# A change to a kernel

A Trainium2 kernel in Tile. Each change is traced through the code before it is run; then its result is given, and at the end why.

## The inputs

From the reference program:

~~~python
kernel_name = 'mk_recurrent_d2_jaxref_r8_93f330'
~~~

The reference program's inputs, by name, type and shape:

~~~text
L0_attn_x: float32 [32, 256, 128]
L0_attn_ln1_g: float32 [2, 128]
L0_attn_ln1_b: float32 [2, 128]
L0_attn_ln2_g: float32 [2, 128]
L0_attn_ln2_b: float32 [2, 128]
L0_attn_wq: float32 [2, 128, 128]
L0_attn_bq: float32 [2, 128]
L0_attn_wk: float32 [2, 128, 128]
L0_attn_bk: float32 [2, 128]
L0_attn_wv: float32 [2, 128, 128]
L0_attn_bv: float32 [2, 128]
L0_attn_wo: float32 [2, 128, 128]
L0_attn_w1: float32 [2, 128, 512]
L0_attn_b1: float32 [2, 512]
L0_attn_w2: float32 [2, 512, 128]
L0_ffn_router_w: float32 [64, 128]
L0_ffn_w_gate: float32 [64, 128, 96]
L0_ffn_w_up: float32 [64, 128, 96]
L0_ffn_w_down: float32 [64, 96, 128]
L0_ffn_ws_gate_up: float32 [128, 192]
L0_ffn_ws_down: float32 [96, 128]
L1_attn_Wq: float32 [128, 128]
L1_attn_bq: float32 [128]
L1_attn_Wk: float32 [2, 128, 128]
L1_attn_bk: float32 [2, 128]
L1_attn_Wv: float32 [2, 128, 128]
L1_attn_bv: float32 [2, 128]
L1_attn_Wo: float32 [128, 128]
L1_attn_bo: float32 [128]
L1_attn_ln_g: float32 [128]
L1_attn_ln_b: float32 [128]
L1_ffn_gate_w: float32 [128, 32]
L1_ffn_shared_gate_w: float32 [128, 256]
L1_ffn_shared_up_w: float32 [128, 256]
L1_ffn_shared_down_w: float32 [256, 128]
L1_ffn_routed_gate_w: float32 [32, 128, 256]
L1_ffn_routed_up_w: float32 [32, 128, 256]
L1_ffn_routed_down_w: float32 [32, 256, 128]
~~~

## The kernel

This version passes the check below. Parts that the changes do not touch are left out, as marked.

~~~python
from contextlib import ExitStack
import concourse.bass as bass
import concourse.tile as tile
from concourse import mybir
from concourse._compat import with_exitstack
F32 = mybir.dt.float32
I32 = mybir.dt.int32
U32 = mybir.dt.uint32
AF = mybir.ActivationFunctionType
ALU = mybir.AluOpType
AX = mybir.AxisListType
PSUM = bass.MemoryType.PSUM
DRAM = bass.MemoryType.DRAM
P = 128
BATCH, SEQ, D = 32, 256, 128
T = BATCH * SEQ
NT = T // P
GT = 4
NG = NT // GT
GW = GT * P
LAYERS, HEADS, DPH, FF0 = 2, 2, 64, 512
E0, K0, C0, F0 = 64, 8, 64, 96
E1, F1 = 32, 256
H1, D1, O1 = 16, 8, 2
S1 = 96
EPS = 1e-5
HALF = T // 2
CONSTS = {"ident": P, "tri": P, "bmask": P, "bones": H1, "rotq": SEQ, "rotk": SEQ}
SMALL0 = {
    "attn": LAYERS * 4 * D, "w1": LAYERS * FF0, "w2": LAYERS * FF0, "g1": LAYERS, "b1": LAYERS,
    "g2": LAYERS, "b2": LAYERS, "bq": LAYERS, "bk": LAYERS, "bv": LAYERS, "fb": LAYERS * 4,
    "router": E0, "sgu": 2 * F0,
}
SMALL1 = {
    "wq": D, "wkv": 4 * D, "wo": D, "bq": 1, "lg": 1, "lb": 1, "router": E1,
    "sg": F1, "su": F1, "sd": F1,
}
def columns(sizes):
    at, out = 0, {}
    for name, n in sizes.items():
        out[name] = (at, at + n)
        at += n
    return out, at
@with_exitstack
def recurrent_kernel(ctx: ExitStack, tc: tile.TileContext, x, consts, small0, wsd, wgu, wd, small1, bias1, wr, out):
    nc = tc.nc
    vec, act, pool, pe, sp = nc.vector, nc.scalar, nc.gpsimd, nc.tensor, nc.sync
    def bcast(ap, axis, n):
        ap = ap.unsqueeze(axis)
        return ap.broadcast_to([n if i == axis else s for i, s in enumerate(ap.shape)])
    keep = ctx.enter_context(tc.tile_pool(name="keep", bufs=1))
    dram = ctx.enter_context(tc.tile_pool(name="dram", bufs=1, space=DRAM))
    psum = ctx.enter_context(tc.tile_pool(name="psum", bufs=4, space=PSUM))
    def bank(tag="mm", bufs=2):
        return psum.tile([P, GW], F32, tag=tag, name=f"ps_{tag}", bufs=bufs)
    tab0 = dram.tile([T + P, D + E0], F32, name="tab0")
    moe0 = dram.tile([T + P, D], F32, name="moe0")
    xslot = dram.tile([S1 * P, D], F32, name="xslot")
    yslot = dram.tile([S1 * P, D], F32, name="yslot")
    def rows(ap, g):
        return ap[g * GW : (g + 1) * GW].rearrange("(t p) d -> p t d", p=P)
    s_all = keep.tile([P, NT, D], F32, name="s_all")
    cc, n_cc = columns(CONSTS)
    con = keep.tile([P, n_cc], F32, name="con")
    sp.dma_start(con, consts)
    def const(name):
        return con[:, cc[name][0] : cc[name][1]]
    ident = const("ident")
    zero = keep.tile([P, GW], F32, name="zero")
    pool.memset(zero, 0.0)
    half = keep.tile([P, 1], F32, name="half")
    vec.memset(half, 0.5)
    power = keep.tile([P, GT], F32, name="power")
    vec.memset(power, -0.5)
    flat = xslot.rearrange("(p a b) d -> p a (b d)", p=P, b=GW // D)
    sp.dma_start(flat, bcast(zero, 1, S1 * D // GW))
    sp.dma_start(tab0[T:], zero[:, : D + E0])
    sp.dma_start(moe0[T:], zero[:, :D])
    def normed(wk, src, dst):
        st = wk.tile([P, GT, 6], F32, name="bn_st")
        mv = wk.tile([P, GT, 2], F32, name="bn_mv", bufs=3)
        rs = wk.tile([P, 2, GT], F32, name="bn_rs", bufs=3)
        for j in range(GT):
            vec.bn_stats(st[:, j], src[:, j])
            vec.bn_aggr(mv[:, j], st[:, j])
        pool.tensor_scalar(rs[:, 0], mv[:, :, 1], 1.0, EPS, ALU.mult, ALU.add)
        pool.tensor_tensor(rs[:, 0], rs[:, 0], power, ALU.pow)
        pool.tensor_scalar(rs[:, 1], mv[:, :, 0], -1.0, 0.0, ALU.mult, ALU.add)
        for j in range(GT):
            pool.tensor_scalar(dst[:, j], src[:, j], rs[:, 1, j : j + 1], rs[:, 0, j : j + 1], ALU.add, ALU.mult)
    def transposed(src):
        ps = bank("tr", 2)
        for j in range(GT):
            pe.transpose(ps[:, j * P : (j + 1) * P], src[:, j], ident)
        return ps
    with ExitStack() as c0:
        w0 = c0.enter_context(tc.tile_pool(name="w0", bufs=1))
        wk = c0.enter_context(tc.tile_pool(name="wk0", bufs=2))
        s0, n_s0 = columns(SMALL0)
        sw = w0.tile([P, n_s0], F32, name="sw0")
        sp.dma_start(sw, small0)
        sd = w0.tile([F0, D], F32, name="sd0")
        sp.dma_start(sd, wsd)
        def par(name, at=0, n=None):
            a, b = s0[name]
            return sw[:, a + at : b if n is None else a + at + n]
        key = w0.tile([P, HALF], F32, name="key")
        fold = w0.tile([P, LAYERS, 7], F32, name="fold")
        for l in range(LAYERS):
            ps = bank()
            for i in range(7):
                w = par("attn", (4 * l + i) * D, D) if i < 3 else par("w1", l * FF0 + (i - 3) * P, P)
                pe.matmul(ps[:, i : i + 1], w, par(("b1", "b2")[i >= 3], l, 1), start=True, stop=True)
            for i, name in enumerate(("bq", "bk", "bv")):
                vec.tensor_tensor(fold[:, l, i : i + 1], ps[:, i : i + 1], par(name, l, 1), ALU.add)
            vec.tensor_tensor(fold[:, l, 3:], ps[:, 3:7], par("fb", 4 * l, 4), ALU.add)
            vec.tensor_scalar(fold[:, l, 3:], fold[:, l, 3:], 1.702, None, ALU.mult)
            vec.tensor_scalar(par("attn", 4 * l * D, 3 * D), par("attn", 4 * l * D, 3 * D), par("g1", l, 1), None, ALU.mult)
            vec.tensor_scalar(par("w1", l * FF0, FF0), par("w1", l * FF0, FF0), par("g2", l, 1), None, ALU.mult)
        vec.tensor_scalar(par("w2"), par("w2"), 1.0 / 1.702, None, ALU.mult)
        def after(ins, earlier):
            for e in earlier:
                tc.add_manual_dep(ins.ins, e.ins.name, order, reason="by function table")
        order = mybir.DependencyInfo(mybir.DependencyClass.NoSync, mybir.DependencyReason.DATA)
        iot = w0.tile([P, GW], F32, name="iot")
        pool.iota(iot, [[-1, GW]], base=GW, channel_multiplier=0, allow_small_or_imprecise_dtypes=True)
        ciota = w0.tile([E0, C0], F32, name="ciota")
        pool.iota(ciota, [[1, C0]], base=0, channel_multiplier=0, allow_small_or_imprecise_dtypes=True)
        half_of = NG // 2
        sel = None
        for q in range(NG):
            g = q // 2 + q % 2 * half_of
            tl = slice(g * GT, (g + 1) * GT)
            xn = s_all[:, tl]
            xi = wk.tile([P, GT, D], F32, tag="z", name="x_in", bufs=4)
            sp.dma_start(xi, rows(x, g))
            normed(wk, xi, xn)
            sp.dma_start(rows(tab0, g)[:, :, :D], xn)
            ps = transposed(xn)
            xt = wk.tile([P, GW], F32, tag="xt", name="xt", bufs=4)
            act.copy(xt, ps)
            lg = bank()
            for j in range(GT):
                pe.matmul(lg[:, j * E0 : (j + 1) * E0], xt[:, j * P : (j + 1) * P], par("router"), start=True, stop=True)
            lg3 = lg[:, : GT * E0].rearrange("p (t e) -> p t e", e=E0)
            nm = wk.tile([P, GT], F32, name="r_nm")
            vec.tensor_reduce(nm, lg3, AX.X, ALU.max, negate=True)
            ex = wk.tile([P, GT, E0], F32, name="r_ex")
            rep = wk.tile([P, GT, E0], F32, name="r_rep")
            m8 = wk.tile([P, GT, K0], F32, name="r_m8")
            for j in range(GT):
                act.activation(ex[:, j], lg3[:, j], AF.Exp, bias=nm[:, j : j + 1])
                vec.max(m8[:, j], ex[:, j])
                vec.match_replace(out=rep[:, j], in_to_replace=m8[:, j], in_values=ex[:, j], imm_value=-1.0)
            den = wk.tile([P, GT], F32, name="r_den")
            vec.tensor_reduce(den, m8, AX.X, ALU.add)
            vec.reciprocal(den, den)
            if g < half_of:
                sel = wk.tile([P, GT, 2, E0], F32, name="sel")
            pick = sel[:, :, g // half_of]
            vec.tensor_scalar(pick, rep, 0.0, None, ALU.is_lt)
            wt = wk.tile([P, GT, E0], F32, name="r_wt")
            vec.tensor_tensor(wt, pick, ex, ALU.mult)
            vec.tensor_tensor(wt, wt, bcast(den, 2, E0), ALU.mult)
            sp.dma_start(rows(tab0, g)[:, :, D:], wt)
            gp, up = bank(), bank()
            pe.matmul(gp[:F0], par("sgu", 0, F0), xt, start=True, stop=True)
            pe.matmul(up[:F0], par("sgu", F0, F0), xt, start=True, stop=True)
            th = wk.tile([F0, GW], F32, tag="m_th", name="s_th")
            act.activation(th, gp[:F0], AF.Tanh, scale=0.5)
            vec.scalar_tensor_tensor(th, th, 1.0, gp[:F0], ALU.add, ALU.mult)
            hs = wk.tile([F0, GW], F32, tag="a_at", name="s_h")
            vec.tensor_tensor(hs, th, up[:F0], ALU.mult)
            yp = bank()
            for j in range(GT):
                pe.matmul(yp[:, j * D : (j + 1) * D], hs[:, j * P : (j + 1) * P], sd, start=True, stop=True)
            ys = wk.tile([P, GT, D], F32, tag="a_v", name="s_y", bufs=4)
            act.mul(ys, yp.rearrange("p (t d) -> p t d", d=D), 0.5)
            sp.dma_start(rows(moe0, g), ys)
            if g < half_of:
                continue
            ps = bank("tr", 2)
            for j in range(GT):
                pe.transpose(ps[:, j * P : (j + 1) * P], sel[:, j].rearrange("p h e -> p (h e)"), ident)
            at = g - half_of
            vec.scalar_tensor_tensor(
                key[:, at * GW : (at + 1) * GW], iot, float(HALF - (at + 1) * GW), ps, ALU.add, ALU.mult
            )
        cand = w0.tile([P, C0], F32, name="cand")
        for r in range(C0 // 8):
            c8 = cand[:, r * 8 : (r + 1) * 8]
            vec.max(c8, key)
            vec.match_replace(out=key, in_to_replace=c8, in_values=key, imm_value=0.0)
        both = w0.tile([E0, 2 * C0], F32, name="both")
        vec.tensor_scalar(both[:, :C0], cand[:E0], 0.0, float(HALF), ALU.is_gt, ALU.mult)
        vec.tensor_tensor(both[:, :C0], both[:, :C0], cand[:E0], ALU.add)
        ps = bank()
        pe.matmul(ps[:E0, :C0], ident[:, E0:], cand, start=True, stop=True)
        vec.tensor_copy(both[:, C0:], ps[:E0, :C0])
        first = w0.tile([E0, C0], F32, name="first")
        for r in range(C0 // 8):
            c8 = first[:, r * 8 : (r + 1) * 8]
            vec.max(c8, both)
            vec.match_replace(out=both, in_to_replace=c8, in_values=both, imm_value=0.0)
        slot = w0.tile([E0, 2, C0], F32, name="slot")
        vec.scalar_tensor_tensor(slot[:, 0], first, 0.0, ciota, ALU.is_equal, ALU.mult)
        vec.tensor_tensor(slot[:, 0], slot[:, 0], first, ALU.subtract)
        vec.tensor_scalar(slot[:, 0], slot[:, 0], float(T), None, ALU.add)
        vec.tensor_copy(slot[:, 1], slot[:, 0])
        ps = bank()
        pe.transpose(ps[:, :E0], slot.rearrange("e h c -> e (h c)"), ident[:E0, :E0])
        gidx = w0.tile([P, E0 // 2], I32, name="gidx")
        sidx = w0.tile([C0, E0], I32, name="sidx")
        pairs = ps[:, :E0].rearrange("p (j h) -> p j h", h=2)
        vec.tensor_copy(gidx[:C0], pairs[:C0, :, 0])
        vec.tensor_copy(gidx[C0:], pairs[C0:, :, 1])
        vec.tensor_copy(sidx, ps[:C0, :E0])
        def experts(q):
            wg = wk.tile([P, 4, 2 * F0], F32, name="e_wg")
            sp.dma_start(wg, wgu[:, 4 * q : 4 * q + 4])
            wdn = wk.tile([F0, 4, D], F32, name="e_wd")
            sp.dma_start(wdn, wd[:, 4 * q : 4 * q + 4])
            gx = wk.tile([P, 2, D + E0], F32, name="e_gx")
            pt = bank("tr", 2)
            for h in range(2):
                pool.indirect_dma_start(
                    out=gx[:, h], out_offset=None, in_=tab0,
                    in_offset=bass.IndirectOffsetOnAxis(ap=gidx[:, 2 * q + h : 2 * q + h + 1], axis=0),
                )
                pe.transpose(pt[:, h * P : (h + 1) * P], gx[:, h, :D], ident)
            yield
            xg = wk.tile([P, 4 * C0], F32, tag="r_ex", name="e_xg")
            act.copy(xg, pt[:, : 4 * C0])
            gu = bank()
            for u in range(2):
                for e in range(4):
                    pe.matmul(
                        gu[:F0, (4 * u + e) * C0 : (4 * u + e + 1) * C0], wg[:, e, u * F0 : (u + 1) * F0],
                        xg[:, e * C0 : (e + 1) * C0], start=True, stop=True,
                    )
            yield
            th = wk.tile([F0, 4 * C0], F32, tag="m_th", name="e_th")
            act.activation(th, gu[:F0, : 4 * C0], AF.Tanh, scale=0.5)
            vec.scalar_tensor_tensor(th, th, 1.0, gu[:F0, : 4 * C0], ALU.add, ALU.mult)
            hs = wk.tile([F0, 4 * C0], F32, tag="r_rep", name="e_h")
            vec.tensor_tensor(hs, th, gu[:F0, 4 * C0 :], ALU.mult)
            yp = bank()
            for e in range(4):
                at = (e % 2) * C0
                pe.matmul(
                    yp[at : at + C0, (e // 2) * D : (e // 2 + 1) * D], hs[:, e * C0 : (e + 1) * C0], wdn[:, e],
                    start=True, stop=True,
                )
            yield
            ye = wk.tile([C0, 4, D], F32, name="e_y")
            for e in range(4):
                at, col = (e % 2) * C0, D + 4 * q + e
                vec.tensor_scalar(
                    ye[:, e], yp[at : at + C0, (e // 2) * D : (e // 2 + 1) * D],
                    gx[at : at + C0, e // 2, col : col + 1], 0.5, ALU.mult, ALU.mult,
                )
                pool.indirect_dma_start(
                    out=moe0, out_offset=bass.IndirectOffsetOnAxis(ap=sidx[:, 4 * q + e : 4 * q + e + 1], axis=0),
                    in_=ye[:, e], in_offset=None, compute_op=ALU.add,
                )
                yield
        order_of = [(0, 0), (1, 0), (2, 0), (0, 1)]
        for p in range(3, NG // 2):
            order_of += [(p, 0), (p - 2, 1)]
        order_of += [(p, 1) for p in range(NG // 2 - 2, NG // 2)]
        def norm_t(g, copy):
            xs = s_all[:, g * GT : (g + 1) * GT]
            z = wk.tile([P, GT, D], F32, name="z", bufs=4)
            normed(wk, xs, z)
            yield
            ps = transposed(z)
            xt = wk.tile([P, GW], F32, tag="xt", name="xt", bufs=4)
            copy(xt, ps)
            yield xt
        def project(g, l, got):
            xt = None
            for xt in norm_t(g, act.copy):
                yield
            w = [par("attn", (4 * l + i) * D, D) for i in range(3)]
            qk = []
            for i, rot in enumerate(("rotq", "rotk")):
                ps = bank()
                pe.matmul(ps, w[i], xt, start=True, stop=True)
                t = wk.tile([P, GW], F32, name=f"a_qk{i}", bufs=4)
                vec.scalar_tensor_tensor(
                    t.rearrange("p (b s) -> p b s", s=SEQ), ps.rearrange("p (b s) -> p b s", s=SEQ),
                    fold[:, l, i : i + 1], bcast(const(rot), 1, 2), ALU.add, ALU.mult,
                )
                qk.append(t)
                yield
            ps = bank()
            for j in range(GT):
                pe.matmul(ps[:, j * D : (j + 1) * D], xt[:, j * P : (j + 1) * P], w[2], start=True, stop=True)
            v = wk.tile([P, GT, D], F32, name="a_v", bufs=4)
            act.copy(v, ps.rearrange("p (t d) -> p t d", d=D))
            got[g] = (qk, v)
            yield
        def softmax(gs, l, qkv, exps, before):
            at = {}
            def scores(g, b):
                qk, v = qkv[g]
                sc = psum.tile([P, HEADS, GW], F32, tag="sc", name="ps_sc", bufs=2)
                for j in range(2):
                    q0 = (2 * b + j) * P
                    for h in range(HEADS):
                        hd = slice(h * DPH, (h + 1) * DPH)
                        pe.matmul(
                            sc[:, h, j * SEQ : (j + 1) * SEQ], qk[0][hd, q0 : q0 + P],
                            qk[1][hd, b * SEQ : (b + 1) * SEQ], start=True, stop=True,
                        )
                nm = wk.tile([P, 4], F32, name="a_nm", bufs=4)
                vec.tensor_reduce(nm, sc.rearrange("p h (j k) -> p (h j) k", k=SEQ), AX.X, ALU.max, negate=True)
                return sc, nm
            def exp(g, b, sc, nm):
                pr = wk.tile([P, 4, SEQ], F32, name="a_pr", bufs=3)
                su = wk.tile([P, 4], F32, name="a_su", bufs=4)
# ... lines 322 to 337 left out
            def turn(g, b, pr):
                pt = wk.tile([P, 2, HEADS, SEQ], F32, name="a_pt", bufs=3)
                for k in range(2):
                    pts = bank("tr", 2)
                    for n in range(4):
                        pe.transpose(pts[:, n * P : (n + 1) * P], pr[:, n, k * P : (k + 1) * P], ident)
                    (act.copy, vec.tensor_copy)[k](pt[:, k], pts.rearrange("p (h q) -> p h q", q=SEQ))
                return (pt,)
            def mix(g, b, pt):
# ... lines 347 to 354 left out
                if b == 0:
                    at[g] = wk.tile([P, GW], F32, name="a_at")
                act.activation(at[g][:, b * SEQ : (b + 1) * SEQ], av[:, :SEQ], AF.Identity, bias=fold[:, l, 2:3])
                return ()
            def add(g, b):
                if b == 0:
                    return None
                ps = bank()
                for j in range(GT):
                    pe.matmul(
                        ps[:, j * D : (j + 1) * D], at[g][:, j * P : (j + 1) * P], par("attn", (4 * l + 3) * D, D),
                        start=True, stop=True,
                    )
                xs = s_all[:, g * GT : (g + 1) * GT]
                vec.tensor_tensor(xs, ps.rearrange("p (t d) -> p t d", d=D), xs, ALU.add)
                return None
            stages = (scores, exp, turn, mix, add)
            items = [(g, b) for g in gs for b in range(2)]
            live = {}
            for t in range(len(items) + len(stages) - 1):
                for n in reversed(range(len(stages))):
                    if 0 <= t - n < len(items):
                        g, b = items[t - n]
                        live[g, b] = stages[n](g, b, *live.pop((g, b), ()))
                        yield
        def widen(xt, l, got, g, silus, before):
            hs = []
            for f in range(4):
                ps = bank()
                pe.matmul(ps, par("w1", l * FF0 + f * P, P), xt, start=True, stop=True)
                h = wk.tile([P, GW], F32, name="m_h", bufs=12)
                ins = act.activation(h, ps, AF.Silu, bias=fold[:, l, 3 + f : 4 + f], scale=1.702)
                after(ins, before)
                silus.append(ins)
                hs.append(h)
                yield
            got[g] = hs
        def second_norm(g, got):
            for got[g] in norm_t(g, act.copy):
                yield
        def narrow(g, l, hs):
            ps = bank()
            for j in range(GT):
                for f in range(4):
                    pe.matmul(
                        ps[:, j * D : (j + 1) * D], hs[f][:, j * P : (j + 1) * P], par("w2", l * FF0 + f * D, D),
                        start=f == 0, stop=f == 3,
                    )
                if j % 2:
                    yield
            xs = s_all[:, g * GT : (g + 1) * GT]
            vec.tensor_tensor(xs, ps.rearrange("p (t d) -> p t d", d=D), xs, ALU.add)
            yield
        def run(*steps):
            steps = list(steps)
            while steps:
                for s in list(steps):
                    if next(s, steps) is steps:
                        steps.remove(s)
                    yield
        def drain(s):
            for _ in s:
                pass
        units = len(order_of)
        def unit(k):
            p, l = order_of[k]
            return (2 * p, 2 * p + 1), l
        qkv, wide, mid = {}, {}, {}
        drain(run(*(project(g, unit(0)[1], qkv) for g in unit(0)[0])))
        silus = []
        def beside(k, exps, new):
            if 1 <= k <= units:
                yield from run(*(second_norm(g, mid) for g in unit(k - 1)[0]))
            if 2 <= k:
                gs, l = unit(k - 2)
                yield from run(*(narrow(g, l, wide.pop(g)) for g in gs))
            if k + 1 < units:
                gs, l = unit(k + 1)
                yield from run(*(project(g, l, qkv) for g in gs))
            if 1 <= k <= units:
                gs, l = unit(k - 1)
                yield from run(*(widen(mid.pop(g), l, wide, g, new, exps) for g in gs))
        for k in range(units + 2):
            exps, new = [], []
            steps = [beside(k, exps, new)]
            if k < units:
                gs, l = unit(k)
                steps = [softmax(gs, l, qkv, exps, silus), *steps, experts(k)]
            drain(run(*steps))
            silus = new
    w1p = ctx.enter_context(tc.tile_pool(name="w1", bufs=1))
    wk = ctx.enter_context(tc.tile_pool(name="wk1", bufs=2))
    s1, n_s1 = columns(SMALL1)
    sw1 = w1p.tile([P, n_s1], F32, name="sw1")
    sp.dma_start(sw1, small1)
    bias = w1p.tile([P, 5 * D], F32, name="bias1")
    sp.dma_start(bias, bias1.broadcast_to([P, 5 * D]))
    def par1(name, at=0, n=None):
        a, b = s1[name]
        return sw1[:, a + at : b if n is None else a + at + n]
    vec.tensor_tensor(par1("wq"), par1("wq"), ident, ALU.add)
    wkv4 = par1("wkv").rearrange("p (k d) -> p k d", d=D)
    vec.tensor_tensor(wkv4, wkv4, bcast(ident, 1, 4), ALU.add)
    xt_all = w1p.tile([P, T], F32, name="xt_all")
    x_all = w1p.tile([P, NT, D], F32, name="x_all")
    hot = w1p.tile([P, NT, E1], F32, name="hot")
    ones = w1p.tile([P, P], F32, name="ones")
    vec.memset(ones, 1.0)
    eiota = w1p.tile([P, E1], F32, name="eiota")
    pool.iota(eiota, [[1, E1]], base=0, channel_multiplier=0, allow_small_or_imprecise_dtypes=True)
    siota = w1p.tile([P, S1], F32, name="siota")
    pool.iota(siota, [[P, S1]], base=0, channel_multiplier=0, allow_small_or_imprecise_dtypes=True)
    piota = w1p.tile([P, 1], F32, name="piota")
    pool.iota(piota, [[0, 1]], base=0, channel_multiplier=1, allow_small_or_imprecise_dtypes=True)
    for g in range(NG):
        tl = slice(g * GT, (g + 1) * GT)
        gr = wk.tile([P, GT, D], F32, tag="gate", name="c_g")
        sp.dma_start(gr, rows(moe0, g))
        sp.dma_start(x_all[:, tl], rows(x, g))
        act.activation(gr, gr, AF.Silu)
        vec.tensor_tensor(gr, gr, s_all[:, tl], ALU.mult)
        vec.tensor_tensor(x_all[:, tl], x_all[:, tl], gr, ALU.add)
        xn = wk.tile([P, GT, D], F32, tag="tok", name="c_xn", bufs=3)
        normed(wk, x_all[:, tl], xn)
        ps = transposed(xn)
        act.copy(xt_all[:, g * GW : (g + 1) * GW], ps)
        lp = bank()
        for j in range(GT):
            pe.matmul(
                lp[:, j * E1 : (j + 1) * E1], xt_all[:, (g * GT + j) * P : (g * GT + j + 1) * P], par1("router"),
                start=True, stop=True,
            )
        lg = wk.tile([P, GT, E1], F32, name="c_lg")
        vec.tensor_copy(lg, lp[:, : GT * E1].rearrange("p (t e) -> p t e", e=E1))
        m8 = wk.tile([P, GT, 8], F32, name="c_m8")
        i8 = wk.tile([P, GT, 8], U32, name="c_i8")
        for j in range(GT):
            vec.max(m8[:, j], lg[:, j])
            vec.max_index(i8[:, j], m8[:, j], lg[:, j])
        fi = wk.tile([P, GT], F32, name="c_fi")
        vec.tensor_copy(fi, i8[:, :, 0])
        vec.tensor_tensor(hot[:, tl], bcast(eiota, 1, GT), bcast(fi, 2, E1), ALU.is_equal)
        score = wk.tile([P, GT], F32, name="c_sc")
        act.activation(score, m8[:, :, 0], AF.Tanh, scale=0.5)
        vec.tensor_scalar(score, score, 0.5, 0.5, ALU.mult, ALU.add)
        for j in range(GT):
            vec.tensor_scalar(s_all[:, g * GT + j], xn[:, j], score[:, j : j + 1], None, ALU.mult)
    dest = w1p.tile([P, NT], I32, name="dest")
    widx = w1p.tile([P, S1], I32, name="widx")
    with tc.tile_pool(name="route", bufs=1) as rt:
        tot = rt.tile([P, E1, NT + 1], F32, name="tot")
# ... lines 506 to 512 left out
        cnt = rt.tile([P, E1], F32, name="cnt")
        vec.tensor_reduce(cnt, tot[:, :, :NT], AX.X, ALU.add)
        pad = rt.tile([P, E1], I32, name="pad")
        vec.tensor_scalar(pad, cnt, float(P - 1), None, ALU.add)
        vec.tensor_scalar(pad, pad, 7, 7, ALU.logical_shift_right, ALU.logical_shift_left)
        padf = rt.tile([P, E1], F32, name="padf")
        vec.tensor_copy(padf, pad)
        vec.tensor_tensor(tot[:, :, NT], padf, cnt, ALU.subtract)
        run = rt.tile([P, E1, NT + 1], F32, name="run")
        tflat, rflat = (t.rearrange("p e t -> p (e t)") for t in (tot, run))
        vec.tensor_tensor_scan(rflat, ones[:, :1].broadcast_to([P, E1 * (NT + 1)]), tflat, 0.0, ALU.mult, ALU.add)
        owner = rt.tile([P, S1], F32, name="owner")
        for q in range(8):
            sq = slice(q * S1 // 8, (q + 1) * S1 // 8)
            tmp = wk.tile([P, S1 // 8, E1], F32, tag="tok", name="tmp", bufs=3)
# ... lines 528 to 532 left out
        place = rt.tile([P, NT], F32, name="place")
        for q in range(nq):
# ... lines 535 to 537 left out
            pos = wk.tile([P, NT // nq, E1], F32, tag="l_q2", name="pos")
# ... lines 539 to 546 left out
        ins = pool.indirect_dma_start(
            out=xslot, out_offset=bass.IndirectOffsetOnAxis(ap=dest[:, t : t + 1], axis=0),
            in_=s_all[:, t], in_offset=None,
        )
# ... lines 551 to 555 left out
    def linear_attention(g):
        xt = xt_all[:, g * GW : (g + 1) * GW]
        ps = bank()
        pe.matmul(ps, par1("wq"), xt, start=True, stop=True)
        qf = wk.tile([P, GW], F32, tag="l_q", name="l_q")
        act.activation(qf, ps, AF.Silu, bias=par1("bq"))
        q2 = wk.tile([P, GW], F32, tag="l_q2", name="l_q2")
        act.activation(q2, qf, AF.Square, bias=half)
        vec.tensor_scalar(qf, qf, 0.5, None, ALU.add)
        ps = bank()
        for j in range(GT):
            pe.matmul(ps[:, j * H1 : (j + 1) * H1], q2[:, j * P : (j + 1) * P], const("bones"), start=True, stop=True)
        norms = wk.tile([P, GT * (1 + O1) * H1], F32, name="l_n")
# ... lines 569 to 571 left out
        kf = wk.tile([P, GT, O1 * D], F32, name="l_k")
        vf = wk.tile([P, GT, O1 * D], F32, name="l_v")
# ... lines 574 to 580 left out
        k2 = wk.tile([P, GT * O1 * H1, D1], F32, tag="l_k2", name="l_k2")
        kflat = kf.rearrange("p t (h d) -> p (t h) d", d=D1)
        act.activation(k2, kflat, AF.Square, bias=half)
# ... lines 584 to 589 left out
        ps = bank("tr", 2)
# ... lines 591 to 599 left out
        st = wk.tile([P, 2, D], F32, name="l_st")
        vec.tensor_tensor(st, st4[:, 0], bcast(const("bmask"), 1, 2), ALU.mult)
        vec.tensor_tensor(st, st4[:, 1], st, ALU.mult)
        ps = bank()
        for j in range(GT):
            pe.matmul(ps[:, j * D : (j + 1) * D], qf[:, j * P : (j + 1) * P], st[:, j // 2], start=True, stop=True)
        o = wk.tile([P, GT, D], F32, tag="tok", name="l_o", bufs=3)
# ... lines 607 to 611 left out
        ps = transposed(o)
        ot = wk.tile([P, GW], F32, tag="chan", name="l_ot", bufs=3)
        act.activation(ot, ps, AF.Identity, bias=par1("lb"), scale=par1("lg"))
        yield
        ps = bank()
# ... lines 617 to 622 left out
    def routed(i):
        xg = wk.tile([P, GT, D], F32, tag="tok", name="e_x", bufs=3)
        ins = sp.dma_start(xg, rows(xslot, i))
        for s in sent[-8:]:
            tc.add_manual_dep(ins.ins, s.ins.name, waits, reason="reads what all the scatters wrote")
        ps = transposed(xg)
        xt = wk.tile([P, GW], F32, tag="chan", name="e_xt", bufs=3)
        act.copy(xt, ps)
        ys = wk.tile([P, GT, D], F32, tag="l_q", name="e_ys")
        for j in range(GT):
            wt = wk.tile([P, 3 * F1], F32, name="e_w", bufs=4)
# ... lines 634 to 643 left out
            hs = wk.tile([P, F1], F32, name="e_hs", bufs=3)
# ... lines 645 to 654 left out
    def finish(g):
        tl = slice(g * GT, (g + 1) * GT)
        xt = xt_all[:, g * GW : (g + 1) * GW]
        hs = wk.tile([P, 2, GW], F32, tag="l_k2", name="f_h")
# ... lines 659 to 664 left out
        ps = bank("tr", 2)
# ... lines 666 to 671 left out
        gr = wk.tile([P, GT, D], F32, tag="gate", name="f_g")
# ... lines 673 to 689 left out
_OUTS = [((BATCH, SEQ, D), "float32")]
def _constants():
# ... lines 692 to 697 left out
    rot[:, :32] = np.tile(np.sin(rad), (1, 2)) + sign * np.tile(np.cos(rad), (1, 2))
    rot = np.tile(rot.T, (HEADS, 1))
# ... lines 700 to 709 left out
def _laid_out(a):
    import numpy as np
    def by_row(w):
        return w.reshape(-1, P, w.shape[-1]).transpose(1, 0, 2).reshape(P, -1)
    def col(v):
        return np.ascontiguousarray(v.reshape(-1, P).T)
    p0, p1 = "L0_attn_", "L1_attn_"
# ... lines 717 to 741 left out
def kernel(**inputs):
# ... lines 743 to 749 left out
    for name, a in _laid_out({k: _np.asarray(v) for k, v in inputs.items()}).items():
        a = _np.ascontiguousarray(a)
        arrays[f"in_{name}_dram"] = a
        args.append(nc.dram_tensor(f"in_{name}_dram", a.shape, _mybir.dt.from_np(a.dtype), kind="ExternalInput").ap())
    for i, (shape, dtype) in enumerate(_OUTS):
        dt = _mybir.dt.from_np(_np.dtype(dtype))
        args.append(nc.dram_tensor(f"out_{i}_dram", shape, dt, kind="ExternalOutput").ap())
# ... lines 757 to 763 left out
~~~

## The check

Each version is built for the chip and then run in the instruction-level simulator with its race detector on. The run must end, and the outputs must be finite and agree with the reference within bounds. A version can fail by a data race, a semaphore race, a deadlock, NaN or inf, wrong values, a read of memory that it has not written, or a refusal by the build. The simulator fills memory that was never written with NaN and refuses most reads of bytes that still belong to an earlier tile. Tile gives a tile its slot at its first write; tiles of one tag take their slots in the order in which the code first writes them, while other ready work may be reordered; a deadlock over slots is found when the kernel is built. The race detector takes semaphore waits and drains, with what follows from them, as order. Queue order serves between TensorE's matmuls and transposes, except in the row-tile case below; on another engine it does not order a compute instruction's write after an earlier compute instruction's read, whatever the distance. It also counts as data races, when nothing orders them, two engines on one PSUM bank and 32-partition quadrant, reads included; two matmuls from different row tiles of one tiling mode into one bank and quadrant; and two Pool instructions in which different Q7 cores both read or both write the same 16 partitions, the cores being counted from each operand's start partition. A wait on an engine's compute instruction covers its earlier compute instructions. Most reads of SBUF or PSUM bytes last written under another tensor's name are refused, padding included.

## Change 1, to the kernel above

~~~diff
--- before.py
+++ after.py
@@ -24,7 +24,6 @@
 H1, D1, O1 = 16, 8, 2
 S1 = 96
 EPS = 1e-5
-HALF = T // 2
 CONSTS = {"ident": P, "tri": P, "bmask": P, "bones": H1, "rotq": SEQ, "rotk": SEQ}
 SMALL0 = {
     "attn": LAYERS * 4 * D, "w1": LAYERS * FF0, "w2": LAYERS * FF0, "g1": LAYERS, "b1": LAYERS,
@@ -53,7 +52,7 @@
     psum = ctx.enter_context(tc.tile_pool(name="psum", bufs=4, space=PSUM))
     def bank(tag="mm", bufs=2):
         return psum.tile([P, GW], F32, tag=tag, name=f"ps_{tag}", bufs=bufs)
-    tab0 = dram.tile([T + P, D + E0], F32, name="tab0")
+    tab0 = dram.tile([T + P, D + E0 + 1], F32, name="tab0")
     moe0 = dram.tile([T + P, D], F32, name="moe0")
     xslot = dram.tile([S1 * P, D], F32, name="xslot")
     yslot = dram.tile([S1 * P, D], F32, name="yslot")
@@ -62,7 +61,6 @@
     s_all = keep.tile([P, NT, D], F32, name="s_all")
     cc, n_cc = columns(CONSTS)
     con = keep.tile([P, n_cc], F32, name="con")
-    sp.dma_start(con, consts)
     def const(name):
         return con[:, cc[name][0] : cc[name][1]]
     ident = const("ident")
@@ -72,10 +70,6 @@
     vec.memset(half, 0.5)
     power = keep.tile([P, GT], F32, name="power")
     vec.memset(power, -0.5)
-    flat = xslot.rearrange("(p a b) d -> p a (b d)", p=P, b=GW // D)
-    sp.dma_start(flat, bcast(zero, 1, S1 * D // GW))
-    sp.dma_start(tab0[T:], zero[:, : D + E0])
-    sp.dma_start(moe0[T:], zero[:, :D])
     def normed(wk, src, dst):
         st = wk.tile([P, GT, 6], F32, name="bn_st")
         mv = wk.tile([P, GT, 2], F32, name="bn_mv", bufs=3)
@@ -98,13 +92,21 @@
         wk = c0.enter_context(tc.tile_pool(name="wk0", bufs=2))
         s0, n_s0 = columns(SMALL0)
         sw = w0.tile([P, n_s0], F32, name="sw0")
+        sd = w0.tile([F0, D], F32, name="sd0")
+        def fetch(g):
+            xi = wk.tile([P, GT, D], F32, name="x_in", bufs=4)
+            sp.dma_start(xi, rows(x, g))
+            return xi
+        fetched = {g: fetch(g) for g in range(2)}
+        sp.dma_start(con, consts)
         sp.dma_start(sw, small0)
-        sd = w0.tile([F0, D], F32, name="sd0")
+        fetched.update({g: fetch(g) for g in range(2, 4)})
         sp.dma_start(sd, wsd)
+        sp.dma_start(tab0[T:], zero[:, : D + E0 + 1])
+        sp.dma_start(moe0[T:], zero[:, :D])
         def par(name, at=0, n=None):
             a, b = s0[name]
             return sw[:, a + at : b if n is None else a + at + n]
-        key = w0.tile([P, HALF], F32, name="key")
         fold = w0.tile([P, LAYERS, 7], F32, name="fold")
         for l in range(LAYERS):
             ps = bank()
@@ -123,114 +125,123 @@
                 tc.add_manual_dep(ins.ins, e.ins.name, order, reason="by function table")
         order = mybir.DependencyInfo(mybir.DependencyClass.NoSync, mybir.DependencyReason.DATA)
         iot = w0.tile([P, GW], F32, name="iot")
-        pool.iota(iot, [[-1, GW]], base=GW, channel_multiplier=0, allow_small_or_imprecise_dtypes=True)
+        for h in range(2):
+            pool.iota(iot[h * E0 : (h + 1) * E0], [[-1, GW]], base=T - h * GW, channel_multiplier=0, allow_small_or_imprecise_dtypes=True)
         ciota = w0.tile([E0, C0], F32, name="ciota")
         pool.iota(ciota, [[1, C0]], base=0, channel_multiplier=0, allow_small_or_imprecise_dtypes=True)
-        half_of = NG // 2
-        sel = None
-        for q in range(NG):
-            g = q // 2 + q % 2 * half_of
-            tl = slice(g * GT, (g + 1) * GT)
-            xn = s_all[:, tl]
-            xi = wk.tile([P, GT, D], F32, tag="z", name="x_in", bufs=4)
-            sp.dma_start(xi, rows(x, g))
-            normed(wk, xi, xn)
-            sp.dma_start(rows(tab0, g)[:, :, :D], xn)
-            ps = transposed(xn)
-            xt = wk.tile([P, GW], F32, tag="xt", name="xt", bufs=4)
-            act.copy(xt, ps)
-            lg = bank()
+        cand = w0.tile([P, NG // 4, C0], F32, name="cand")
+        keys, lent = {}, {}
+        def enter(p):
+            sel = wk.tile([P, GT, 2, E0], F32, name="sel")
+            for h in range(2):
+                g = 2 * p + h
+                xn = s_all[:, g * GT : (g + 1) * GT]
+                xi = fetched.pop(g, None) or fetch(g)
+                normed(wk, xi, xn)
+                yield
+                sp.dma_start(rows(tab0, g)[:, :, :D], xn)
+                ps = transposed(xn)
+                xt = wk.tile([P, GW], F32, name="xs", bufs=4)
+                act.copy(xt, ps)
+                lent[g] = xt
+                yield
+                lg = bank()
+                for j in range(GT):
+                    pe.matmul(lg[:, j * E0 : (j + 1) * E0], xt[:, j * P : (j + 1) * P], par("router"), start=True, stop=True)
+                lg3 = lg[:, : GT * E0].rearrange("p (t e) -> p t e", e=E0)
+                nm = wk.tile([P, GT], F32, name="r_nm")
+                vec.tensor_reduce(nm, lg3, AX.X, ALU.max, negate=True)
+                ex = wk.tile([P, GT, E0], F32, name="r_ex")
+                rep = wk.tile([P, GT, E0], F32, name="r_rep")
+                m8 = wk.tile([P, GT, K0], F32, name="r_m8")
+                for j in range(GT):
+                    act.activation(ex[:, j], lg3[:, j], AF.Exp, bias=nm[:, j : j + 1])
+                yield
+                for j in range(GT):
+                    vec.max(m8[:, j], ex[:, j])
+                    vec.match_replace(out=rep[:, j], in_to_replace=m8[:, j], in_values=ex[:, j], imm_value=-1.0)
+                wt = wk.tile([P, GT, E0 + 1], F32, name="r_wt")
+                vec.tensor_reduce(wt[:, :, E0], m8, AX.X, ALU.add)
+                vec.reciprocal(wt[:, :, E0], wt[:, :, E0])
+                vec.tensor_scalar(sel[:, :, h], rep, 0.0, None, ALU.is_lt)
+                vec.tensor_tensor(wt[:, :, :E0], sel[:, :, h], ex, ALU.mult)
+                sp.dma_start(rows(tab0, g)[:, :, D:], wt)
+                yield
+            ps = bank("tr", 2)
             for j in range(GT):
-                pe.matmul(lg[:, j * E0 : (j + 1) * E0], xt[:, j * P : (j + 1) * P], par("router"), start=True, stop=True)
-            lg3 = lg[:, : GT * E0].rearrange("p (t e) -> p t e", e=E0)
-            nm = wk.tile([P, GT], F32, name="r_nm")
-            vec.tensor_reduce(nm, lg3, AX.X, ALU.max, negate=True)
-            ex = wk.tile([P, GT, E0], F32, name="r_ex")
-            rep = wk.tile([P, GT, E0], F32, name="r_rep")
-            m8 = wk.tile([P, GT, K0], F32, name="r_m8")
-            for j in range(GT):
-                act.activation(ex[:, j], lg3[:, j], AF.Exp, bias=nm[:, j : j + 1])
-                vec.max(m8[:, j], ex[:, j])
-                vec.match_replace(out=rep[:, j], in_to_replace=m8[:, j], in_values=ex[:, j], imm_value=-1.0)
-            den = wk.tile([P, GT], F32, name="r_den")
-            vec.tensor_reduce(den, m8, AX.X, ALU.add)
-            vec.reciprocal(den, den)
-            if g < half_of:
-                sel = wk.tile([P, GT, 2, E0], F32, name="sel")
-            pick = sel[:, :, g // half_of]
-            vec.tensor_scalar(pick, rep, 0.0, None, ALU.is_lt)
-            wt = wk.tile([P, GT, E0], F32, name="r_wt")
-            vec.tensor_tensor(wt, pick, ex, ALU.mult)
-            vec.tensor_tensor(wt, wt, bcast(den, 2, E0), ALU.mult)
-            sp.dma_start(rows(tab0, g)[:, :, D:], wt)
+                pe.transpose(ps[:, j * P : (j + 1) * P], sel[:, j].rearrange("p h e -> p (h e)"), ident)
+            if p % 2 == 0:
+                keys[p // 2] = wk.tile([P, 2 * GW], F32, name="key")
+            vec.scalar_tensor_tensor(
+                keys[p // 2][:, p % 2 * GW : (p % 2 + 1) * GW], iot, float(-2 * p * GW), ps, ALU.add, ALU.mult
+            )
+            yield
+        def shared(g, silus, before):
+            xt = lent.pop(g)
             gp, up = bank(), bank()
             pe.matmul(gp[:F0], par("sgu", 0, F0), xt, start=True, stop=True)
             pe.matmul(up[:F0], par("sgu", F0, F0), xt, start=True, stop=True)
-            th = wk.tile([F0, GW], F32, tag="m_th", name="s_th")
-            act.activation(th, gp[:F0], AF.Tanh, scale=0.5)
-            vec.scalar_tensor_tensor(th, th, 1.0, gp[:F0], ALU.add, ALU.mult)
-            hs = wk.tile([F0, GW], F32, tag="a_at", name="s_h")
-            vec.tensor_tensor(hs, th, up[:F0], ALU.mult)
+            hs = wk.tile([F0, GW], F32, tag="h", name="s_h")
+            ins = act.activation(hs, gp[:F0], AF.Silu)
+            after(ins, before)
+            silus.append(ins)
+            vec.tensor_tensor(hs, hs, up[:F0], ALU.mult)
+            yield
             yp = bank()
             for j in range(GT):
                 pe.matmul(yp[:, j * D : (j + 1) * D], hs[:, j * P : (j + 1) * P], sd, start=True, stop=True)
-            ys = wk.tile([P, GT, D], F32, tag="a_v", name="s_y", bufs=4)
-            act.mul(ys, yp.rearrange("p (t d) -> p t d", d=D), 0.5)
+            ys = wk.tile([P, GT, D], F32, tag="y", name="s_y")
+            act.copy(ys, yp.rearrange("p (t d) -> p t d", d=D))
             sp.dma_start(rows(moe0, g), ys)
-            if g < half_of:
-                continue
-            ps = bank("tr", 2)
-            for j in range(GT):
-                pe.transpose(ps[:, j * P : (j + 1) * P], sel[:, j].rearrange("p h e -> p (h e)"), ident)
-            at = g - half_of
-            vec.scalar_tensor_tensor(
-                key[:, at * GW : (at + 1) * GW], iot, float(HALF - (at + 1) * GW), ps, ALU.add, ALU.mult
-            )
-        cand = w0.tile([P, C0], F32, name="cand")
-        for r in range(C0 // 8):
-            c8 = cand[:, r * 8 : (r + 1) * 8]
-            vec.max(c8, key)
-            vec.match_replace(out=key, in_to_replace=c8, in_values=key, imm_value=0.0)
-        both = w0.tile([E0, 2 * C0], F32, name="both")
-        vec.tensor_scalar(both[:, :C0], cand[:E0], 0.0, float(HALF), ALU.is_gt, ALU.mult)
-        vec.tensor_tensor(both[:, :C0], both[:, :C0], cand[:E0], ALU.add)
-        ps = bank()
-        pe.matmul(ps[:E0, :C0], ident[:, E0:], cand, start=True, stop=True)
-        vec.tensor_copy(both[:, C0:], ps[:E0, :C0])
-        first = w0.tile([E0, C0], F32, name="first")
-        for r in range(C0 // 8):
-            c8 = first[:, r * 8 : (r + 1) * 8]
-            vec.max(c8, both)
-            vec.match_replace(out=both, in_to_replace=c8, in_values=both, imm_value=0.0)
-        slot = w0.tile([E0, 2, C0], F32, name="slot")
-        vec.scalar_tensor_tensor(slot[:, 0], first, 0.0, ciota, ALU.is_equal, ALU.mult)
-        vec.tensor_tensor(slot[:, 0], slot[:, 0], first, ALU.subtract)
-        vec.tensor_scalar(slot[:, 0], slot[:, 0], float(T), None, ALU.add)
-        vec.tensor_copy(slot[:, 1], slot[:, 0])
-        ps = bank()
-        pe.transpose(ps[:, :E0], slot.rearrange("e h c -> e (h c)"), ident[:E0, :E0])
+            yield
+        def largest(dst, src):
+            for r in range(C0 // 8):
+                c8 = dst[:, r * 8 : (r + 1) * 8]
+                vec.max(c8, src)
+                vec.match_replace(out=src, in_to_replace=c8, in_values=src, imm_value=0.0)
+                yield
         gidx = w0.tile([P, E0 // 2], I32, name="gidx")
         sidx = w0.tile([C0, E0], I32, name="sidx")
-        pairs = ps[:, :E0].rearrange("p (j h) -> p j h", h=2)
-        vec.tensor_copy(gidx[:C0], pairs[:C0, :, 0])
-        vec.tensor_copy(gidx[C0:], pairs[C0:, :, 1])
-        vec.tensor_copy(sidx, ps[:C0, :E0])
-        def experts(q):
+        def places():
+            top = w0.tile([P, C0], F32, name="top")
+            yield from largest(top, cand.rearrange("p q c -> p (q c)"))
+            both = w0.tile([E0, 2 * C0], F32, name="both")
+            vec.tensor_copy(both[:, :C0], top[:E0])
+            ps = bank()
+            pe.matmul(ps[:E0, :C0], ident[:, E0:], top, start=True, stop=True)
+            vec.tensor_copy(both[:, C0:], ps[:E0, :C0])
+            first = w0.tile([E0, C0], F32, name="first")
+            yield from largest(first, both)
+            slot = w0.tile([E0, 2, C0], F32, name="slot")
+            vec.scalar_tensor_tensor(slot[:, 0], first, 0.0, ciota, ALU.is_equal, ALU.mult)
+            vec.tensor_tensor(slot[:, 0], slot[:, 0], first, ALU.subtract)
+            vec.tensor_scalar(slot[:, 0], slot[:, 0], float(T), None, ALU.add)
+            vec.tensor_copy(slot[:, 1], slot[:, 0])
+            ps = bank()
+            pe.transpose(ps[:, :E0], slot.rearrange("e h c -> e (h c)"), ident[:E0, :E0])
+            pairs = ps[:, :E0].rearrange("p (j h) -> p j h", h=2)
+            vec.tensor_copy(gidx[:C0], pairs[:C0, :, 0])
+            vec.tensor_copy(gidx[C0:], pairs[C0:, :, 1])
+            vec.tensor_copy(sidx, ps[:C0, :E0])
+            yield
+        def experts(q, silus, before):
             wg = wk.tile([P, 4, 2 * F0], F32, name="e_wg")
             sp.dma_start(wg, wgu[:, 4 * q : 4 * q + 4])
             wdn = wk.tile([F0, 4, D], F32, name="e_wd")
             sp.dma_start(wdn, wd[:, 4 * q : 4 * q + 4])
-            gx = wk.tile([P, 2, D + E0], F32, name="e_gx")
-            pt = bank("tr", 2)
+            gx = wk.tile([P, 2, D + E0 + 1], F32, name="e_gx")
             for h in range(2):
                 pool.indirect_dma_start(
                     out=gx[:, h], out_offset=None, in_=tab0,
                     in_offset=bass.IndirectOffsetOnAxis(ap=gidx[:, 2 * q + h : 2 * q + h + 1], axis=0),
                 )
+                yield
+            pt = bank("tr", 2)
+            for h in range(2):
                 pe.transpose(pt[:, h * P : (h + 1) * P], gx[:, h, :D], ident)
-            yield
-            xg = wk.tile([P, 4 * C0], F32, tag="r_ex", name="e_xg")
+            xg = wk.tile([P, 4 * C0], F32, name="e_xg")
             act.copy(xg, pt[:, : 4 * C0])
+            yield
             gu = bank()
             for u in range(2):
                 for e in range(4):
@@ -238,12 +249,12 @@
                         gu[:F0, (4 * u + e) * C0 : (4 * u + e + 1) * C0], wg[:, e, u * F0 : (u + 1) * F0],
                         xg[:, e * C0 : (e + 1) * C0], start=True, stop=True,
                     )
-            yield
-            th = wk.tile([F0, 4 * C0], F32, tag="m_th", name="e_th")
-            act.activation(th, gu[:F0, : 4 * C0], AF.Tanh, scale=0.5)
-            vec.scalar_tensor_tensor(th, th, 1.0, gu[:F0, : 4 * C0], ALU.add, ALU.mult)
-            hs = wk.tile([F0, 4 * C0], F32, tag="r_rep", name="e_h")
-            vec.tensor_tensor(hs, th, gu[:F0, 4 * C0 :], ALU.mult)
+            hs = wk.tile([F0, 4 * C0], F32, tag="h", name="e_h")
+            ins = act.activation(hs, gu[:F0, : 4 * C0], AF.Silu)
+            after(ins, before)
+            silus.append(ins)
+            vec.tensor_tensor(hs, hs, gu[:F0, 4 * C0 :], ALU.mult)
+            yield
             yp = bank()
             for e in range(4):
                 at = (e % 2) * C0
@@ -252,12 +263,12 @@
                     start=True, stop=True,
                 )
             yield
-            ye = wk.tile([C0, 4, D], F32, name="e_y")
+            ye = wk.tile([C0, 4, D], F32, tag="y", name="e_y")
             for e in range(4):
                 at, col = (e % 2) * C0, D + 4 * q + e
                 vec.tensor_scalar(
-                    ye[:, e], yp[at : at + C0, (e // 2) * D : (e // 2 + 1) * D],
-                    gx[at : at + C0, e // 2, col : col + 1], 0.5, ALU.mult, ALU.mult,
+                    ye[:, e], yp[at : at + C0, (e // 2) * D : (e // 2 + 1) * D], gx[at : at + C0, e // 2, col : col + 1],
+                    gx[at : at + C0, e // 2, D + E0 :], ALU.mult, ALU.mult,
                 )
                 pool.indirect_dma_start(
                     out=moe0, out_offset=bass.IndirectOffsetOnAxis(ap=sidx[:, 4 * q + e : 4 * q + e + 1], axis=0),
@@ -420,26 +431,42 @@
             p, l = order_of[k]
             return (2 * p, 2 * p + 1), l
         qkv, wide, mid = {}, {}, {}
+        drain(enter(0))
         drain(run(*(project(g, unit(0)[1], qkv) for g in unit(0)[0])))
         silus = []
+        entries = {0: (1, 2), 1: (3, 4), 2: (5, 6), 3: (7,)}
         def beside(k, exps, new):
             if 1 <= k <= units:
                 yield from run(*(second_norm(g, mid) for g in unit(k - 1)[0]))
             if 2 <= k:
                 gs, l = unit(k - 2)
                 yield from run(*(narrow(g, l, wide.pop(g)) for g in gs))
+            for p in entries.get(k, ()):
+                yield from enter(p)
             if k + 1 < units:
                 gs, l = unit(k + 1)
                 yield from run(*(project(g, l, qkv) for g in gs))
             if 1 <= k <= units:
                 gs, l = unit(k - 1)
                 yield from run(*(widen(mid.pop(g), l, wide, g, new, exps) for g in gs))
+            for g in list(lent):
+                yield from shared(g, new, exps)
+        def choose(k):
+            if 1 <= k <= NG // 4:
+                q = k - 1
+                yield from largest(cand[:, q], keys.pop(q))
+            if k == NG // 4 + 1:
+                yield from places()
         for k in range(units + 2):
             exps, new = [], []
-            steps = [beside(k, exps, new)]
+            if k == 2:
+                flat = xslot.rearrange("(p a b) d -> p a (b d)", p=P, b=GW // D)
+                sp.dma_start(flat, bcast(zero, 1, S1 * D // GW))
+            steps = [beside(k, exps, new), choose(k)]
+            steps += [experts(q, new, exps) for q in range(E0 // 4) if q // 2 + 6 == k]
             if k < units:
                 gs, l = unit(k)
-                steps = [softmax(gs, l, qkv, exps, silus), *steps, experts(k)]
+                steps = [softmax(gs, l, qkv, exps, silus), *steps]
             drain(run(*steps))
             silus = new
     w1p = ctx.enter_context(tc.tile_pool(name="w1", bufs=1))
~~~

### Trace

1. Hunks in order.
- `HALF` is removed.
- `tab0` widens to D+E0+1 = 193 columns.
- The `con` load, the `xslot` fill and the `tab0`/`moe0` tail fills move.
- `fetch` adds tag `x_in` with bufs=4, separate from `z`.
- `key` leaves w0 and becomes a wk tile of [P, 1024] with 2 slots.
- `iot` is built by two Pool iotas, on partitions 0-63 and 64-127.
- `cand` becomes [P, 4, 64].
- The entry loop splits into `enter(p)` and `shared(g)`, joined by the dict `lent`, with tag `xs` bufs=4.
- `largest`, `places` and `choose(k)` replace the straight selection.
- `experts` uses Silu, tags `h` and `y`, its own `e_xg`, and a reciprocal read from column 192 of `gx`.
- The driver adds `drain(enter(0))`, `entries` and the `choose` steps, moves the `experts` steps to k >= 6, and fills `xslot` at k == 2.

2. Is `HALF` still read anywhere? Its printed uses were in the key and `both` lines, which are rewritten. Left-out lines cannot be searched. The tail fill `zero[:, : D + E0 + 1]` takes 193 of 512 columns, after `pool.memset(zero, 0.0)`. `con` is loaded before the first `transposed` in code order, so Tile's dependency gives `ident` its writer.

3. Key arithmetic. For half h, `iot` holds T - h*512 - c, and p adds -1024p. The key is T - t with t = (2p+h)*512 + c. First: p=0, h=0, c=0 gives 8192. Last: p=7, h=1, c=511 gives 8192 - 512 - 511 - 7168 = 1. It is always positive, and unselected tokens give 0. `places` returns T - first = t, or T + ciota for an empty place. The four quarters keep 64 each per half, which contains the 64 earliest overall. The selection values hold.

4. Key lifetimes. keys[0] comes from p=0,1 and is complete at k=0; `choose(1)` pops it. keys[1] is from p=2 (k=0) and p=3 (k=1), popped at k=2. keys[2] is from p=4 (k=1) and p=5 (k=2), popped at k=3. keys[3] is from p=6,7 (k=2,3), popped at k=4. `choose(5)` runs `places`, and `experts` starts at k=6. At k=1 keys[2] needs the slot of keys[0]. `largest` takes eight rounds, while `beside` first runs second_norm and 14 entry steps, so the key[0] readers are already written in the code. Two slots suffice.

5. The expert reciprocal. `rows(tab0, g)[:, :, D:]` is 65 columns, matching `wt` of [P, GT, 65]: 64 masked exponentials and the reciprocal. `gx[at : at + C0, e // 2, D + E0 :]` is one column, a [64, 1] scalar of F32, as is the first scalar. For padding rows both are 0, so the product is 0. `vec.tensor_scalar` has one PSUM input, `yp`, which the PSUM rules allow. Silu replaces 0.5*g*(1+tanh(g/2)), the same function, and the 0.5 factor is dropped accordingly.

6. Tag `x_in`: four prefetches fill four slots. The fifth, g=4, waits on the readers of g=0, which are in `normed` of `enter(0)`, earlier in the code. No cycle arises there.

7. Space, printed tiles only, in bytes per partition.
- keep: 32768 + 3648 + 2048 + 20 = 38484.
- w0: 13400 + 512 + 56 + 2048 + 256 + 1024 + 128 + 256 + 256 + 512 + 256 + 512 = 19216.
- wk: x_in 8192, sel 4096, xs 8192, r_ex and r_rep 4096, r_m8 256, r_wt 2080, key 8192, h and y 8192, e_wg 6144, e_wd 4096, e_gx 3088, e_xg 2048, xt and z 16384, a_qk0/1 16384, a_v 8192, a_pr and a_pt 24576, a_at 4096, m_h 24576, small ones 544. The sum is 153424.

The total is 211124 against 208 KiB = 212992, the usable figure the Trainium skill's SBUF page gives as approximate. The margin is 1868 bytes, and parts of `exp` and `mix` are left out, so a refusal is possible but not shown.

8. Tag `xs`. The writer is `act.copy(xt, ps)` on `xt = wk.tile([P, GW], F32, name="xs", bufs=4)`. The readers are the router matmuls in `enter` and, through `lent[g] = xt`, the `gp` and `up` matmuls of `shared(g)`. How many are live before the first `shared`? `drain(enter(0))` lends g=0,1. At k=0, `beside` skips second_norm and narrow, then runs `for p in entries.get(k, ())` with (1, 2): `enter(1)` lends g=2,3 and `enter(2)` lends g=4,5. Then come the projections, and only then `for g in list(lent): yield from shared(g, new, exps)`. Six tiles are lent against four slots.

9. Can the scheduler bring `shared(0)` forward to free a slot? The fifth xs write, g=4, needs the slot of g=0, which is released only after `pe.matmul(gp[:F0], ..., xt)` and the `up` matmul of g=0. Those matmuls do not depend on g=4 through data. They do write `gp, up = bank(), bank()`, of PSUM tag `mm` with two slots, whose tiles are first written in code order. Earlier in that order stands `lg = bank()` of g=4, written by `pe.matmul(lg[...], xt[...], par("router"))`, which reads xs of g=4.
- xs(4) waits for the release of xs(0).
- That release waits for gp(0) and up(0).
- gp(0) stands behind lg(4) in the `mm` order.
- lg(4) waits for xs(4).

The cycle closes with no alternative slot. The interleaved `softmax` and the two projections of k=0 add further `mm` tiles but never read xs(0), so they cannot release it.

10. Is the count kinder elsewhere? k=1 lends g=6-9 (four), k=2 lends g=10-13 (four), k=3 lends g=14,15. Those fit if the previous ones are drained. Only k=0 exceeds four, and it comes first.

11. Silu ordering edges. In `shared`, `after(ins, before)` takes the exps listed so far in the same k, and the next k's exps follow `silus`. The edges point backward in code, so they add no cycle of their own. Tags `h` and `y` have short lives: `shared` runs at k ≤ 3 and `experts` at k ≥ 6.

12. The two iotas: Pool writes disjoint partitions 0-63 and 64-127, and the only reader is VectorE, which Tile orders by semaphore. Between the two iotas no same-partition Pool pair arises.

13. Weighing. The arithmetic, key lifetimes and new operands close. Space is tight but not shown to overflow. The xs/mm cycle at k=0 follows from printed lines and holds on every schedule that keeps tag order. The forecast is a deadlock over slots, found when the kernel is built, at the fifth `xs` tile.

Verdict before the run: it deadlocks (chance of passing: 6 in 100).

### Result

The version deadlocked.

~~~text
DeadlockException: Deadlock detected!
Tile xs_570 (needed by I-571, InstTensorCopy from kernel.py::145) is waiting for a slot of tag 'xs' (without tag= or offset=, a tile's tag is its name) of pool 'wk0' (bufs=4); all of that tag's slots are held by xs_161, xs_215, xs_377, xs_469.
Tile x_in_1782 (needed by I-1783, InstDMACopy from kernel.py::98) is waiting for a slot of tag 'x_in' (without tag= or offset=, a tile's tag is its name) of pool 'wk0' (bufs=4); all of that tag's slots are held by x_in_1031, x_in_1122, x_in_1228, x_in_1309.
Tile ps_tr_686 (needed by I-687, InstMatmult from kernel.py::354) is waiting for a slot of tag 'tr' of pool 'psum' (bufs=2); all of that tag's slots are held by ps_tr_565, ps_tr_657.
Tile e_wg_4038 (needed by I-4039, InstDMACopy from kernel.py::229) is waiting for a slot of tag 'e_wg' (without tag= or offset=, a tile's tag is its name) of pool 'wk0' (bufs=2); all of that tag's slots are held by e_wg_3574, e_wg_3582.
Tile e_wd_4040 (needed by I-4041, InstDMACopy from kernel.py::231) is waiting for a slot of tag 'e_wd' (without tag= or offset=, a tile's tag is its name) of pool 'wk0' (bufs=2); all of that tag's slots are held by e_wd_3576, e_wd_3584.
If the tiles on a line above must be live at the same time, raise bufs= for their tag or give some of them another tag.
  line 785, in kernel: with _tile.TileContext(nc) as tc:
~~~

## Trying a fix

Steps 8 and 9 found it. `xs_570` is the `xs` tile of g=4, and the holders `xs_161`, `xs_215`, `xs_377`, `xs_469` are those of g=0 to 3. At most four groups may be lent before `shared` runs, so `entries` has to admit only pair 1 at k=0.

~~~diff
--- before.py
+++ after.py
@@ -435,5 +435,5 @@
         drain(run(*(project(g, unit(0)[1], qkv) for g in unit(0)[0])))
         silus = []
-        entries = {0: (1, 2), 1: (3, 4), 2: (5, 6), 3: (7,)}
+        entries = {0: (1,), 1: (2, 3), 2: (4, 5), 3: (6, 7)}
         def beside(k, exps, new):
             if 1 <= k <= units:
~~~

Each k now lends at most four groups: 0-3, 4-7, 8-11, 12-15, all returned by `shared` before the next. Pair 1 is entered before its projection at k=0, and pair 2 before its own at k=1. `keys[q]` is complete at k=q, one step before `choose(q + 1)`. No tile grows, so the narrow space margin stays as it was. The left-out parts, that margin and a fault hidden behind the deadlock remain the risks. Chance of passing: 77 in 100.

The patched version passed the check.

The run confirms that the order builds and keeps the values; the patched version was not run on a chip. The patch cures the fault. It gives up entering pair 2 beside k=0: pairs 2, 4 and 6 each move one k later. "`entries` has to admit only pair 1" is too strong: calling `shared` between the two entries would also bound the lending. "Each k now lends" is loose: `drain(enter(0))` lends g=0 and g=1 before k=0.

## Why change 1 failed

The rule is the stated one for Tile, that tiles of a tag are first written in code order, and with it that a slot comes free only after its tile's last use, here a read. `shared(0)` cannot move ahead, because its `gp` and `up` take tag `mm` after g=4's `lg`. The message does not name `mm`, so that link rests on the code.

Before the change, each group's `gp` and `up` matmuls stood in the same pass of the loop as its `xt`, so no tile was lent.

On a chip. The build stops while the instructions are being ordered, so no program exists and nothing reaches a chip.

The trace in hindsight. Steps 8 and 9 decided it. The run confirms the count in step 8.

Step 4 is false in "14 entry steps": `enter` yields four times per h and once after the key, so nine for p=3 and eight before p=4 writes `keys[2]`, 17. Its conclusion stands.

Recounted, step 7's 211124 and 1868 hold for the printed tiles without padding; Tile pads SBUF tiles to 32 bytes per partition, so the real margin is somewhat smaller. It left `exp` and `mix` open. The patched version has the same tiles and builds, so space is settled there. Step 10's counts are right.

To carry over. When a tile is handed to a later generator through a dict, count how many are lent before the first consumer appears in code order, and compare that with its tag's `bufs`. If the count is larger, check whether the consumers can be scheduled ahead; they cannot where they need a tile whose tag order places it behind a reader of the waiting tile.
